# A change to a kernel

A Trainium2 kernel in raw Bass. Each change is traced through the code before it is run; then its result is given, and at the end why.

## The inputs

From the reference program:

~~~python
kernel_name = 'mk_adj_resnorm_d2_adj_r2_66ee2d'
~~~

The reference program's inputs, by name, type and shape:

~~~text
x: float32 [64, 128, 384]
adj: float32 [64, 128, 128]
L0_gnn_Wq: float32 [384, 384]
L0_gnn_bq: float32 [384]
L0_gnn_Wk: float32 [384, 384]
L0_gnn_bk: float32 [384]
L0_gnn_Wv: float32 [384, 384]
L0_gnn_bv: float32 [384]
L0_gnn_beta: float32 []
L1_gnn_W_left: float32 [2, 384, 384]
L1_gnn_W_right: float32 [2, 384, 384]
L1_gnn_W_lin: float32 [2, 384, 384]
L1_gnn_b_lin: float32 [2, 384]
L1_gnn_ln_a: float32 [2, 384]
L1_gnn_ln_b: float32 [2, 384]
~~~

## The kernel

This version passes the check below. Parts that the changes do not touch are left out, as marked.

~~~python
from contextlib import ExitStack
import numpy as np
import concourse.bass as bass
from concourse import mybir
F32 = mybir.dt.float32
F32R = mybir.dt.float32r
ALU = mybir.AluOpType
ACT = mybir.ActivationFunctionType
AX = mybir.AxisListType
P = 128
NB, N, D = 64, 128, 384
H = 12
HD = D // H
GB = 4
G = NB // GB
T = GB * N
DC = D // P
HPC = P // HD
TR = H // HPC
NTR = GB * HPC
L = 2
VW = HD + 1
MASKED = -9000000000000000.0
LN_EPS, L1_EPS, SUM_EPS = 1e-5, 1e-3, 1e-10
def block0_first():
    return [("A", k) for k in range(2 * DC)] + [("B", b) for b in range(GB)]
def attention_step(q):
    units = []
    if q < NTR:
        units.append(("S", q))
    if 0 <= q - 2 < NTR:
        units.append(("T", q - 2))
    if 0 <= q - 3 < NTR:
        units.append(("V", q - 3))
    return units
def block0_alone():
    units = block0_first()
    for q in range(NTR + 3):
        units += attention_step(q)
    return units + [("XL",)] + [("D", c) for c in range(DC)]
def block1_alone():
    units = [("R",)]
    for l in range(L):
        units += [("N", l, k) for k in range(2 * DC)]
        units += [("H", l, b) for b in range(GB)]
        units += [("U", l, 0), ("U", l, 1), ("E", l, 0), ("E", l, 1)]
        units += [("C", l, b) for b in range(GB)]
        units += [("Y", l)]
        if l < L - 1:
            units += [("W", c) for c in range(DC)]
    return units
def both():
    units = [("R",)]
    a = block0_first()
    n0 = [("N", 0, k) for k in range(2 * DC)]
    h0 = [("H", 0, b) for b in range(GB)]
    for x, y in zip(a[:6], n0):
        units += [x, y]
    for x, y in zip(a[6:], h0):
        units += [x, y]
    fill = {
        0: [("U", 0, 0)], 1: [("U", 0, 1)], 2: [("E", 0, 0), ("E", 0, 1)],
        3: [("C", 0, 0)], 4: [("C", 0, 1)], 5: [("C", 0, 2)], 6: [("C", 0, 3), ("Y", 0)],
        9: [("W", 0)], 10: [("W", 1), ("W", 2)],
        12: [("N", 1, 0)], 13: [("N", 1, 1)], 14: [("N", 1, 2)], 15: [("N", 1, 3)],
        16: [("N", 1, 4)], 17: [("N", 1, 5)], 18: [("H", 1, 0), ("XL",)],
    }
    for q in range(NTR + 3):
        units += attention_step(q) + fill.get(q, [])
    units += [("H", 1, 1), ("U", 1, 0), ("H", 1, 2), ("D", 0), ("U", 1, 1), ("E", 1, 0), ("D", 1), ("H", 1, 3),
              ("E", 1, 1), ("D", 2), ("C", 1, 0), ("C", 1, 1), ("C", 1, 2), ("C", 1, 3), ("Y", 1)]
    return units
def graph_blocks(nc, xT_d, xn_d, adj_d, adjT_d, wq_d, wk_d, wv_d, bq_d, bk_d, bv_d, beta_d,
                 wl_d, wr_d, wlin_d, blin_d, lna_col_d, lnb_col_d, lna_d, lnb_d, out_d):
    with ExitStack() as ctx:
        def sb(name, shape, dt=F32):
            return ctx.enter_context(nc.sbuf_tensor(name, shape, dt))
        def bank(name):
            return ctx.enter_context(nc.psum_tensor(name, [P, 512], F32))
        def sem(name):
            return ctx.enter_context(nc.semaphore(name))
# ... lines 82 to 94 left out
        half = sb("half", [P, 2, GB])
        xT = sb("xT", [P, DC, T])
        xn = sb("xn", [P, GB, D])
        adj = sb("adj", [P, GB, N])
        bias = sb("bias", [P, GB, N])
        qkT = sb("qkT", [P, 2, DC, T])
        v = sb("v", [P, GB, H, VW])
        sm = sb("sm", [P, 2, TR, N])
        nmax = sb("nmax", [P, 2, TR])
        pr = sb("pr", [P, 2, TR, N])
        prT = sb("prT", [P, 2, TR, N])
        rden = sb("rden", [P, 2, H])
        att = sb("att", [P, 2, D])
        st0 = sb("st0", [P, GB, 6])
        mv0 = sb("mv0", [P, GB, 2])
        ve0 = sb("ve0", [P, GB])
        rs0 = sb("rs0", [P, GB])
        x1T_hi = sb("x1T_hi", [P, DC, T], F32R)
        x1T_lo = sb("x1T_lo", [P, DC, T], F32R)
        h1T_hi = sb("h1T_hi", [P, DC, T], F32R)
        h1T_lo = sb("h1T_lo", [P, DC, T], F32R)
        hT = sb("hT", [P, DC, T])
        x1 = sb("x1", [P, GB, D])
        adj1 = sb("adj1", [P, 2, GB, N])
# ... lines 119 to 123 left out
        cs = sb("cs", [P, GB, D + 1])
        st1 = sb("st1", [P, GB, 6])
        mv1 = sb("mv1", [P, GB, 2])
        sc = sb("sc", [P, 5, GB])
        stf = sb("stf", [P, GB, 6])
        mvf = sb("mvf", [P, GB, 2])
        rsf = sb("rsf", [P, 2, GB])
        bank_p0, bank_s0, bank_s1, bank_t, bank_o, bank_p1, bank_u, bank_c = (
            bank(n) for n in ("bank_p0", "bank_s0", "bank_s1", "bank_t", "bank_o", "bank_p1", "bank_u", "bank_c"))
        bank_s = [bank_s0, bank_s1]
        d_banks = [bank_t, bank_p0, bank_t]
# ... lines 135 to 138 left out
        w1_hi_done = sem("w1_hi_done")
        w1_lo_done = sem("w1_lo_done")
# ... lines 141 to 146 left out
        st_out = sem("st_out")
        qk_mm = sem("qk_mm")
        qk_sb = sem("qk_sb")
        v_mm = sem("v_mm")
        v_sb = sem("v_sb")
        pen_ok = sem("pen_ok")
        bias_ok = sem("bias_ok")
        s_mm = sem("s_mm")
        s_sb = sem("s_sb")
        nmax_ok = sem("nmax_ok")
        exp_ok = sem("exp_ok")
        pt_mm = sem("pt_mm")
        pt_sb = sem("pt_sb")
        o_mm = sem("o_mm")
# ... lines 161 to 166 left out
        rs0_ok = sem("rs0_ok")
        x1_ok = sem("x1_ok")
        x1T_mm = sem("x1T_mm")
        x1T_hi_ok = sem("x1T_hi_ok")
# ... lines 171 to 174 left out
        n_mm = sem("n_mm")
# ... lines 176 to 187 left out
        sc_ok = sem("sc_ok")
        sd_ok = sem("sd_ok")
        y_ok = sem("y_ok")
        yT_mm = sem("yT_mm")
        h1_ok = sem("h1_ok")
        h1_hi_ok = sem("h1_hi_ok")
# ... lines 194 to 199 left out
        vef_ok = sem("vef_ok")
        rsf_ok = sem("rsf_ok")
        carrier = sem("carrier")
        out_ok = sem("out_ok")
        def some(value):
            return not isinstance(value, int) or value > 0
        def alone(eng):
            eng.sem_inc(carrier, 1)
        block = ctx.enter_context(nc.Block())
        stage = [nT[:, :, 0, 0:D], nT[:, :, 1, 0:D], hT[:, :, 0:D]]
        w1_src = [w[l].rearrange("(c p) n -> p c n", p=P) for l in range(L) for w in (wl_d, wr_d, wlin_d)]
        def over_iterations(eng, unit):
            for u in block0_alone():
                unit(u, 0, None)
            for u in both():
                unit(u, 1, 0)
            with eng.Fori(2, G) as g:
                for u in both():
                    unit(u, g, g - 1)
            for u in block1_alone():
                unit(u, None, G - 1)
        @block.sync
        def _(eng):
            def load_block0(g, at):
                if some(n := g * GB):
                    eng.wait_ge(v_mm, n)
                alone(eng)
                eng.dma_start(xT[:, :, :], xT_d[at]).then_inc(ld_xT, 16)
                if some(n := g * NTR):
                    eng.wait_ge(s_sb, n)
                alone(eng)
                eng.dma_start(adj[:, :, :], adj_d[at]).then_inc(ld_adj, 16)
# ... lines 232 to 248 left out
            def store(h, at):
                eng.wait_ge(out_ok, (h + 1) * GB)
                alone(eng)
                eng.dma_start(out_d[at], cs[:, :, 0:D]).then_inc(st_out, 16)
# ... lines 253 to 286 left out
        def _(eng):
            eng.memset(ident[:, :], 0.0).then_inc(ident_zero, 1)
            eng.memset(half[:, 0, :], -0.5).then_inc(const_done, 1)
            eng.memset(half[:, 1, :], 0.5).then_inc(const_done, 1)
            eng.memset(v[:, :, :, HD:VW], 1.0).then_inc(const_done, 1)
            eng.memset(hl[:, :, D:D + 1], 1.0).then_inc(const_done, 1)
            eng.wait_ge(ident_zero, 1)
            eng.affine_select(out=ident[:, :], in_=ident[:, :], compare_op=ALU.not_equal, fill=1.0,
                              base=0, pattern=[[-1, P]], channel_multiplier=1).then_inc(const_done, 1)
            for i in range(3 * L):
                eng.wait_ge(w1_hi_done, i + 1)
                eng.tensor_tensor(w1_lo[:, i // 3, i % 3, :, :], stage[i % 3],
                                  w1_hi[:, i // 3, i % 3, :, :].bitcast(F32), ALU.subtract).then_inc(w1_lo_done, 1)
            def unit(u, g, h):
                if u[0] == "V" and u[1] % HPC == HPC - 1:
                    b = u[1] // HPC
                    eng.wait_ge(att_ok, g * GB + b + 1)
                    eng.wait_ge(ld_xn, (g + 1) * 16)
                    eng.tensor_tensor(xn[:, b, :], xn[:, b, :], att[:, b % 2, :], ALU.add).then_inc(res0_ok, 1)
                elif u[0] == "XL":
                    eng.wait_ge(ve0_ok, g + 1)
                    if some(n := g * GB):
                        eng.wait_ge(x1_ok, n)
                    eng.tensor_tensor(rs0[:, :], ve0[:, :], half[:, 0, :], ALU.pow).then_inc(rs0_ok, 1)
                elif u[0] == "R":
                    eng.wait_ge(x1T_lo_ok, (h + 1) * DC)
                    if some(n := h * (2 * L)):
                        eng.wait_ge(u_mm, n)
                    eng.tensor_tensor(hT[:, :, :], x1T_hi[:, :, :].bitcast(F32), x1T_lo[:, :, :].bitcast(F32),
                                      ALU.add).then_inc(hT0_ok, 1)
                    eng.wait_ge(ld_adj1, (h + 1) * 32)
                    if some(n := h * (2 * L)):
                        eng.wait_ge(u_sb, n)
                    alone(eng)
                    eng.affine_select(out=tri[:, :, 0, :], in_=adj1[:, 1, :, :], compare_op=ALU.is_ge, fill=0.0,
                                      base=0, pattern=[[0, GB], [-1, N]], channel_multiplier=1).then_inc(tri_ok, 1)
                    eng.affine_select(out=tri[:, :, 1, :], in_=adj1[:, 0, :, :], compare_op=ALU.is_gt, fill=0.0,
                                      base=0, pattern=[[0, GB], [1, N]], channel_multiplier=-1).then_inc(tri_ok, 1)
                    if some(n := h * GB):
                        eng.wait_ge(res1_ok, n)
                    eng.wait_ge(x1_ok, (h + 1) * GB)
                    alone(eng)
                    eng.tensor_copy(x1[:, :, :], xn[:, :, :]).then_inc(x1_kept, 1)
                elif u[0] == "W":
                    c = u[1]
                    eng.wait_ge(h1_hi_ok, h * DC + c + 1)
                    eng.tensor_tensor(h1T_lo[:, c, :], hT[:, c, :], h1T_hi[:, c, :].bitcast(F32),
                                      ALU.subtract).then_inc(h1_lo_ok, 1)
                elif u[0] == "Y":
                    l = u[1]
                    eng.wait_ge(sc_ok, h * (4 * L) + 4 * l + 1)
                    eng.tensor_tensor(sc[:, 1, :], sc[:, 0, :], half[:, 1, :], ALU.pow).then_inc(sd_ok, 1)
                    if l == L - 1:
                        eng.wait_ge(vef_ok, h + 1)
                        eng.tensor_tensor(rsf[:, 1, :], rsf[:, 0, :], half[:, 0, :], ALU.pow).then_inc(rsf_ok, 1)
            eng.wait_ge(const_done, 5)
            over_iterations(eng, unit)
        @block.scalar
        def _(eng):
            for i in range(3 * L):
                eng.wait_ge(ld_w1s[i], 16)
                eng.activation(w1_hi[:, i // 3, i % 3, :, :], stage[i % 3], ACT.Copy).then_inc(w1_hi_done, 1)
                if i == 2:
                    eng.wait_ge(ld_w0, 7 * 16)
            def unit(u, g, h):
                if u[0] == "A":
                    i, c = divmod(u[1], DC)
                    eng.wait_ge(qk_mm, g * (2 * DC) + u[1] + 1)
                    if some(n := g * NTR):
                        eng.wait_ge(s_mm, n)
                    eng.activation(qkT[:, i, c, :], bank_p0[:, :], ACT.Identity,
                                   bias=bqk[:, i, c:c + 1]).then_inc(qk_sb, 1)
                elif u[0] == "S":
                    q = u[1]
                    eng.wait_ge(nmax_ok, g * NTR + q + 1)
                    if some(n := g * NTR + q - 1):
                        eng.wait_ge(pt_mm, n)
                    for j in range(TR):
                        last = eng.activation(pr[:, q % 2, j, :], sm[:, q % 2, j, :], ACT.Exp,
                                              bias=nmax[:, q % 2, j:j + 1])
                    last.then_inc(exp_ok, 1)
                elif u[0] == "T":
                    q = u[1]
                    eng.wait_ge(pt_mm, g * NTR + q + 1)
                    if some(n := g * NTR + q - 1):
                        eng.wait_ge(o_mm, n)
                    eng.activation(prT[:, q % 2, :, :], bank_t[:, 0:TR * N], ACT.Copy).then_inc(pt_sb, 1)
                elif u[0] == "D":
                    c = u[1]
                    eng.wait_ge(x1T_mm, g * DC + c + 1)
                    if some(n := g * (L * GB) + GB - L * GB):
                        eng.wait_ge(hl_mm, n)
                    eng.activation(x1T_hi[:, c, :], d_banks[c][:, :], ACT.Copy).then_inc(x1T_hi_ok, 1)
                elif u[0] == "N":
                    l, k = u[1], u[2]
                    side, c = divmod(k, DC)
# ... lines 383 to 408 left out
        def _(eng):
            def make_bias(g):
                eng.wait_ge(ld_adj, (g + 1) * 16)
                if some(n := g * NTR):
                    eng.wait_ge(s_sb, n)
                eng.tensor_scalar(bias[:, :, :], adj[:, :, :], 0.0, MASKED, ALU.is_le, ALU.mult).then_inc(pen_ok, 1)
                eng.wait_ge(pen_ok, g + 1)
                eng.scalar_tensor_tensor(out=bias[:, :, :], in0=adj[:, :, :], scalar=beta[:, 0:1], in1=bias[:, :, :],
                                         op0=ALU.mult, op1=ALU.add).then_inc(bias_ok, 1)
            def unit(u, g, h):
                if u[0] == "A" and u[1] == 2:
                    make_bias(g)
                elif u[0] == "B":
                    b = u[1]
                    eng.wait_ge(v_mm, g * GB + b + 1)
                    if some(n := g * NTR + HPC * (b + 1) - NTR):
                        eng.wait_ge(o_mm, n)
                    eng.tensor_tensor(v[:, b, :, 0:HD], bank_p0[:, 0:D].rearrange("p (h d) -> p h d", h=H),
                                      bv_b[:, :].rearrange("p (h d) -> p h d", h=H), ALU.add).then_inc(v_sb, 1)
                elif u[0] == "S":
                    q = u[1]
                    b = q // HPC
                    eng.wait_ge(s_mm, g * NTR + q + 1)
                    if some(n := g * NTR + q - 1):
                        eng.wait_ge(exp_ok, n)
                    eng.wait_ge(bias_ok, g + 1)
                    eng.scalar_tensor_tensor(
                        out=sm[:, q % 2, :, :], in0=bank_s[q % 2][:, 0:TR * N].rearrange("p (t n) -> p t n", t=TR),
                        scalar=float(1.0 / np.sqrt(HD)),
                        in1=bias[:, b:b + 1, :].to_broadcast([P, TR, N]), op0=ALU.mult, op1=ALU.add).then_inc(s_sb, 1)
                    eng.wait_ge(s_sb, g * NTR + q + 1)
                    eng.tensor_reduce(nmax[:, q % 2, :], sm[:, q % 2, :, :], AX.X, ALU.max,
                                      negate=True).then_inc(nmax_ok, 1)
                elif u[0] == "V":
                    q = u[1]
                    b = q // HPC
                    if q % HPC == HPC - 1:
                        o = bank_o[:, 0:H * VW].rearrange("p (h d) -> p h d", h=H)
                        eng.wait_ge(o_mm, g * NTR + q + 1)
                        eng.reciprocal(rden[:, b % 2, :], o[:, :, HD]).then_inc(rden_ok, 1)
                        eng.wait_ge(rden_ok, g * GB + b + 1)
                        if some(n := g * GB + b - 1):
                            eng.wait_ge(res0_ok, n)
                        eng.tensor_tensor(att[:, b % 2, :].rearrange("p (h d) -> p h d", h=H), o[:, :, 0:HD],
                                          rden[:, b % 2, :].unsqueeze(2).to_broadcast([P, H, HD]),
                                          ALU.mult).then_inc(att_ok, 1)
                    if b > 0 and q % HPC == 1:
                        stats0(g, b - 1)
                elif u[0] == "XL":
                    stats0(g, GB - 1)
                    for b in range(GB):
                        eng.wait_ge(st0_ok, g * GB + b + 1)
                        alone(eng)
                        last = eng.bn_aggr(mv0[:, b, :], st0[:, b, :])
                    last.then_inc(mv0_ok, 1)
                    eng.wait_ge(mv0_ok, g + 1)
                    eng.tensor_scalar(ve0[:, :], mv0[:, :, 1], LN_EPS, None, ALU.add).then_inc(ve0_ok, 1)
                elif u[0] == "D":
                    c = u[1]
                    if c == 0:
                        eng.wait_ge(rs0_ok, g + 1)
                        for b in range(GB):
                            eng.tensor_scalar(xn[:, b, :], xn[:, b, :], mv0[:, b, 0:1], rs0[:, b:b + 1],
                                              ALU.subtract, ALU.mult).then_inc(x1_ok, 1)
                    eng.wait_ge(x1T_hi_ok, g * DC + c + 1)
                    eng.tensor_tensor(x1T_lo[:, c, :], d_banks[c][:, :], x1T_hi[:, c, :].bitcast(F32),
                                      ALU.subtract).then_inc(x1T_lo_ok, 1)
                elif u[0] == "H":
                    l, b = u[1], u[2]
# ... lines 478 to 500 left out
                    l, b = u[1], u[2]
                    eng.wait_ge(c_sb, h * (GB * L) + GB * l + b + 1)
                    eng.bn_stats(st1[:, b, :], cs[:, b, 0:D]).then_inc(st1_ok, 1)
                elif u[0] == "Y":
                    context_norm(u[1], h)
                elif u[0] == "W":
                    c = u[1]
                    eng.wait_ge(h1_ok, h * DC + c + 1)
                    if some(n := h * (L * GB)):
                        eng.wait_ge(hl_mm, n)
                    eng.tensor_copy(h1T_hi[:, c, :], hT[:, c, :]).then_inc(h1_hi_ok, 1)
            def stats0(g, b):
                eng.wait_ge(res0_ok, g * GB + b + 1)
                eng.bn_stats(st0[:, b, :], xn[:, b, :]).then_inc(st0_ok, 1)
            def context_norm(l, h):
                eng.wait_ge(st1_ok, h * (GB * L) + GB * l + GB)
                alone(eng)
                for b in range(GB):
                    last = eng.bn_aggr(mv1[:, b, :], st1[:, b, :])
                last.then_inc(mv1_ok, 1)
                eng.wait_ge(mv1_ok, h * L + l + 1)
                eng.tensor_scalar(sc[:, 0, :], mv1[:, :, 1], float(D) / (D - 1), None, ALU.mult).then_inc(sc_ok, 1)
                eng.tensor_scalar(sc[:, 2, :], cs[:, :, D], SUM_EPS, None, ALU.add).then_inc(sc_ok, 1)
                eng.wait_ge(sc_ok, h * (4 * L) + 4 * l + 2)
                eng.wait_ge(sd_ok, h * L + l + 1)
                eng.scalar_tensor_tensor(out=sc[:, 3, :], in0=sc[:, 2, :], scalar=L1_EPS, in1=sc[:, 1, :],
                                         op0=ALU.mult, op1=ALU.add).then_inc(sc_ok, 1)
                eng.wait_ge(sc_ok, h * (4 * L) + 4 * l + 3)
                eng.reciprocal(sc[:, 4, :], sc[:, 3, :]).then_inc(sc_ok, 1)
                eng.wait_ge(sc_ok, h * (4 * L) + 4 * l + 4)
                if l < L - 1:
                    for b in range(GB):
                        eng.tensor_scalar(cs[:, b, 0:D], cs[:, b, 0:D], mv1[:, b, 0:1], sc[:, 4, b:b + 1],
                                          ALU.subtract, ALU.mult).then_inc(y_ok, 1)
                    return
                for b in range(GB):
                    eng.scalar_tensor_tensor(out=cs[:, b, 0:D], in0=cs[:, b, 0:D], scalar=mv1[:, b, 0:1],
                                             in1=lna_b[:, :], op0=ALU.subtract, op1=ALU.mult).then_inc(fa_ok, 1)
                for b in range(GB):
                    eng.wait_ge(fa_ok, h * GB + b + 1)
                    eng.scalar_tensor_tensor(out=cs[:, b, 0:D], in0=cs[:, b, 0:D], scalar=sc[:, 4, b:b + 1],
                                             in1=lnb_b[:, :], op0=ALU.mult, op1=ALU.add).then_inc(fb_ok, 1)
                for b in range(GB):
                    eng.wait_ge(fb_ok, h * GB + b + 1)
                    eng.wait_ge(x1_kept, h + 1)
                    eng.scalar_tensor_tensor(out=cs[:, b, 0:D], in0=cs[:, b, 0:D], scalar=0.0,
                                             in1=x1[:, b, :], op0=ALU.max, op1=ALU.add).then_inc(res1_ok, 1)
                for b in range(GB):
                    eng.wait_ge(res1_ok, h * GB + b + 1)
                    eng.bn_stats(stf[:, b, :], cs[:, b, 0:D]).then_inc(stf_ok, 1)
                for b in range(GB):
                    eng.wait_ge(stf_ok, h * GB + b + 1)
                    alone(eng)
                    last = eng.bn_aggr(mvf[:, b, :], stf[:, b, :])
                last.then_inc(mvf_ok, 1)
                eng.wait_ge(mvf_ok, h + 1)
                eng.tensor_scalar(rsf[:, 0, :], mvf[:, :, 1], LN_EPS, None, ALU.add).then_inc(vef_ok, 1)
                eng.wait_ge(rsf_ok, h + 1)
                for b in range(GB):
                    eng.tensor_scalar(cs[:, b, 0:D], cs[:, b, 0:D], mvf[:, b, 0:1], rsf[:, 1, b:b + 1],
                                      ALU.subtract, ALU.mult).then_inc(out_ok, 1)
            eng.wait_ge(ld_w0, 7 * 16)
            eng.wait_ge(ld_w1, 6 * 16)
            over_iterations(eng, unit)
        @block.tensor
        def _(eng):
            def split_product(out, w_hi, w_lo, x_hi, x_lo):
                for c in range(DC):
                    for n, (a, b) in enumerate(((w_hi, x_hi), (w_hi, x_lo), (w_lo, x_hi))):
                        last = eng.matmul(out, a(c), b(c), start=(c == 0 and n == 0), stop=(c == DC - 1 and n == 2))
                return last
            def unit(u, g, h):
                if u[0] == "A":
                    i, m = divmod(u[1], DC)
                    if u[1] == 0:
# ... lines 576 to 592 left out
                    last.then_inc(v_mm, 1)
                elif u[0] == "S":
                    q = u[1]
                    b, j = divmod(q, HPC)
                    rows = slice(j * HD, (j + 1) * HD)
                    eng.wait_ge(qk_sb, (g + 1) * (2 * DC))
                    if some(n := g * NTR + q - 1):
                        eng.wait_ge(s_sb, n)
                    for c in range(TR):
                        last = eng.matmul(bank_s[q % 2][:, c * N:(c + 1) * N], qkT[rows, 0, c, b * N:(b + 1) * N],
                                          qkT[rows, 1, c, b * N:(b + 1) * N], start=True, stop=True)
                    last.then_inc(s_mm, 1)
                elif u[0] == "T":
                    q = u[1]
                    eng.wait_ge(exp_ok, g * NTR + q + 1)
                    if some(n := g * NTR + q):
                        eng.wait_ge(pt_sb, n)
                    if q == 0:
                        if some(n := g * DC):
                            eng.wait_ge(x1T_lo_ok, n)
                    for c in range(TR):
                        last = eng.transpose(bank_t[:, c * N:(c + 1) * N], pr[:, q % 2, c, :], ident[:, :])
                    last.then_inc(pt_mm, 1)
                elif u[0] == "V":
                    q = u[1]
                    b, j = divmod(q, HPC)
                    eng.wait_ge(pt_sb, g * NTR + q + 1)
                    eng.wait_ge(v_sb, g * GB + b + 1)
                    if j == 0:
                        if some(n := g * GB + b):
                            eng.wait_ge(att_ok, n)
                    for c in range(TR):
                        hh = c * HPC + j
                        last = eng.matmul(bank_o[:, hh * VW:(hh + 1) * VW], prT[:, q % 2, c, :], v[:, b, hh, :],
                                          start=True, stop=True)
                    last.then_inc(o_mm, 1)
                elif u[0] == "D":
                    c = u[1]
                    if c == 0:
                        eng.wait_ge(pt_sb, (g + 1) * NTR)
                        eng.wait_ge(v_sb, (g + 1) * GB)
                    if c == 2:
                        eng.wait_ge(x1T_lo_ok, g * DC + 1)
# ... lines 636 to 639 left out
                elif u[0] == "N":
                    l, k = u[1], u[2]
                    side, m = divmod(k, DC)
                    x_hi, x_lo = (x1T_hi, x1T_lo) if l == 0 else (h1T_hi, h1T_lo)
                    if k == 0:
                        if l == 0:
                            eng.wait_ge(x1T_lo_ok, (h + 1) * DC)
# ... lines 647 to 655 left out
                    cols = slice(m * P, (m + 1) * P)
                    split_product(bank_p1[:, :],
                                  lambda c: w1_hi[:, l, side, c, cols], lambda c: w1_lo[:, l, side, c, cols],
                                  lambda c: x_hi[:, c, :], lambda c: x_lo[:, c, :]).then_inc(n_mm, 1)
                elif u[0] == "H":
                    l, b = u[1], u[2]
                    x_hi, x_lo = (x1T_hi, x1T_lo) if l == 0 else (h1T_hi, h1T_lo)
                    if b == 0:
                        eng.wait_ge(n_sb, h * (2 * DC * L) + 2 * DC * (l + 1))
                    else:
                        if some(n := h * (GB * L) + GB * l + b):
                            eng.wait_ge(hl_sb, n)
                    rows = slice(b * N, (b + 1) * N)
                    split_product(bank_p1[:, 0:D],
                                  lambda c: x_hi[:, c, rows], lambda c: x_lo[:, c, rows],
                                  lambda c: w1_hi[:, l, 2, c, :], lambda c: w1_lo[:, l, 2, c, :]).then_inc(hl_mm, 1)
                elif u[0] == "U":
                    l, p = u[1], u[2]
# ... lines 674 to 710 left out
_OUT = ("out_dram", (G, P, GB, D))
def kernel(**inputs):
# ... lines 713 to 719 left out
    def columns(b):
        return b.reshape(DC, P).T
# ... lines 722 to 737 left out
    args = [nc.dram_tensor(k, w.shape, _mybir.dt.from_np(w.dtype), kind="ExternalInput").ap() for k, w in arrays.items()]
    args.append(nc.dram_tensor(_OUT[0], _OUT[1], F32, kind="ExternalOutput").ap())
# ... lines 740 to 744 left out
~~~

## The check

Each version is built for the chip and then run in the instruction-level simulator with its race detector on. The run must end, and the outputs must be finite and agree with the reference within bounds. A version can fail by a data race, a semaphore race, a deadlock, NaN or inf, wrong values, a read of memory that it has not written, or a refusal by the build. The simulator fills memory that was never written with NaN and refuses most reads of bytes that still belong to an earlier tile.

## Change 1, to the kernel above

~~~diff
--- before.py
+++ after.py
@@ -16,8 +16,7 @@
 T = GB * N
 DC = D // P
 HPC = P // HD
-TR = H // HPC
-NTR = GB * HPC
+NQ = GB * DC
 L = 2
 VW = HD + 1
 MASKED = -9000000000000000.0
@@ -26,31 +25,34 @@
     return [("A", k) for k in range(2 * DC)] + [("B", b) for b in range(GB)]
 def attention_step(q):
     units = []
-    if q < NTR:
+    if q % DC == 0 and q < NQ:
+        units.append(("K", q // DC))
+    if q < NQ:
         units.append(("S", q))
-    if 0 <= q - 2 < NTR:
+    if 0 <= q - 2 < NQ:
         units.append(("T", q - 2))
-    if 0 <= q - 3 < NTR:
+    if 0 <= q - 3 < NQ:
         units.append(("V", q - 3))
     return units
+STEPS = NQ + 3
 def block0_alone():
     units = block0_first()
-    for q in range(NTR + 3):
+    for q in range(STEPS):
         units += attention_step(q)
-    return units + [("XL",)] + [("D", c) for c in range(DC)]
+    return units + [("X", 0), ("X", 1)] + [("D", c) for c in range(DC)]
 def block1_alone():
-    units = [("R",)]
+    units = [("F",), ("R",)]
     for l in range(L):
         units += [("N", l, k) for k in range(2 * DC)]
         units += [("H", l, b) for b in range(GB)]
         units += [("U", l, 0), ("U", l, 1), ("E", l, 0), ("E", l, 1)]
         units += [("C", l, b) for b in range(GB)]
-        units += [("Y", l)]
         if l < L - 1:
+            units += [("Y", 0), ("Y", 1), ("Y", 2)]
             units += [("W", c) for c in range(DC)]
     return units
 def both():
-    units = [("R",)]
+    units = [("F",), ("R",)]
     a = block0_first()
     n0 = [("N", 0, k) for k in range(2 * DC)]
     h0 = [("H", 0, b) for b in range(GB)]
@@ -59,16 +61,16 @@
     for x, y in zip(a[6:], h0):
         units += [x, y]
     fill = {
-        0: [("U", 0, 0)], 1: [("U", 0, 1)], 2: [("E", 0, 0), ("E", 0, 1)],
-        3: [("C", 0, 0)], 4: [("C", 0, 1)], 5: [("C", 0, 2)], 6: [("C", 0, 3), ("Y", 0)],
-        9: [("W", 0)], 10: [("W", 1), ("W", 2)],
-        12: [("N", 1, 0)], 13: [("N", 1, 1)], 14: [("N", 1, 2)], 15: [("N", 1, 3)],
-        16: [("N", 1, 4)], 17: [("N", 1, 5)], 18: [("H", 1, 0), ("XL",)],
+        0: [("U", 0, 0)], 1: [("U", 0, 1), ("E", 0, 0)], 2: [("C", 0, 0), ("E", 0, 1)],
+        3: [("C", 0, 1), ("C", 0, 2)], 4: [("C", 0, 3), ("Y", 0)], 5: [("Y", 1)], 6: [("Y", 2)],
+        7: [("W", 0)], 8: [("W", 1), ("W", 2)],
+        9: [("N", 1, 0)], 10: [("N", 1, 1)], 11: [("N", 1, 2)], 12: [("N", 1, 3)], 13: [("N", 1, 4)],
+        14: [("N", 1, 5), ("X", 0), ("H", 1, 0)],
     }
-    for q in range(NTR + 3):
+    for q in range(STEPS):
         units += attention_step(q) + fill.get(q, [])
-    units += [("H", 1, 1), ("U", 1, 0), ("H", 1, 2), ("D", 0), ("U", 1, 1), ("E", 1, 0), ("D", 1), ("H", 1, 3),
-              ("E", 1, 1), ("D", 2), ("C", 1, 0), ("C", 1, 1), ("C", 1, 2), ("C", 1, 3), ("Y", 1)]
+    units += [("U", 1, 0), ("H", 1, 1), ("X", 1), ("H", 1, 2), ("U", 1, 1), ("E", 1, 0), ("H", 1, 3),
+              ("D", 0), ("E", 1, 1), ("C", 1, 0), ("D", 1), ("C", 1, 1), ("D", 2), ("C", 1, 2), ("C", 1, 3)]
     return units
 def graph_blocks(nc, xT_d, xn_d, adj_d, adjT_d, wq_d, wk_d, wv_d, bq_d, bk_d, bv_d, beta_d,
                  wl_d, wr_d, wlin_d, blin_d, lna_col_d, lnb_col_d, lna_d, lnb_d, out_d):
@@ -99,20 +101,19 @@
         bias = sb("bias", [P, GB, N])
         qkT = sb("qkT", [P, 2, DC, T])
         v = sb("v", [P, GB, H, VW])
-        sm = sb("sm", [P, 2, TR, N])
-        nmax = sb("nmax", [P, 2, TR])
-        pr = sb("pr", [P, 2, TR, N])
-        prT = sb("prT", [P, 2, TR, N])
+        kz = sb("kz", [P, 2, DC, HPC, N])
+        sm = sb("sm", [P, 2, HPC, N])
+        nmax = sb("nmax", [P, 2, HPC])
+        pr = sb("pr", [P, 2, HPC, N])
+        prT = sb("prT", [P, 2, HPC, N])
         rden = sb("rden", [P, 2, H])
         att = sb("att", [P, 2, D])
         st0 = sb("st0", [P, GB, 6])
         mv0 = sb("mv0", [P, GB, 2])
         ve0 = sb("ve0", [P, GB])
         rs0 = sb("rs0", [P, GB])
-        x1T_hi = sb("x1T_hi", [P, DC, T], F32R)
-        x1T_lo = sb("x1T_lo", [P, DC, T], F32R)
-        h1T_hi = sb("h1T_hi", [P, DC, T], F32R)
-        h1T_lo = sb("h1T_lo", [P, DC, T], F32R)
+        hT_hi = sb("hT_hi", [P, DC, T], F32R)
+        hT_lo = sb("hT_lo", [P, DC, T], F32R)
         hT = sb("hT", [P, DC, T])
         x1 = sb("x1", [P, GB, D])
         adj1 = sb("adj1", [P, 2, GB, N])
@@ -147,6 +148,8 @@
         st_out = sem("st_out")
         qk_mm = sem("qk_mm")
         qk_sb = sem("qk_sb")
+        kz_zero = sem("kz_zero")
+        kz_ok = sem("kz_ok")
         v_mm = sem("v_mm")
         v_sb = sem("v_sb")
         pen_ok = sem("pen_ok")
@@ -210,14 +213,16 @@
         w1_src = [w[l].rearrange("(c p) n -> p c n", p=P) for l in range(L) for w in (wl_d, wr_d, wlin_d)]
         def over_iterations(eng, unit):
             for u in block0_alone():
-                unit(u, 0, None)
+                unit(u, 0, None, None)
             for u in both():
-                unit(u, 1, 0)
+                if u[0] != "F":
+                    unit(u, 1, 0, None)
             with eng.Fori(2, G) as g:
                 for u in both():
-                    unit(u, g, g - 1)
+                    unit(u, g, g - 1, g - 2)
             for u in block1_alone():
-                unit(u, None, G - 1)
+                unit(u, None, G - 1, G - 2)
+            unit(("F",), None, None, G - 1)
         @block.sync
         def _(eng):
             def load_block0(g, at):
@@ -225,7 +230,7 @@
                     eng.wait_ge(v_mm, n)
                 alone(eng)
                 eng.dma_start(xT[:, :, :], xT_d[at]).then_inc(ld_xT, 16)
-                if some(n := g * NTR):
+                if some(n := g * NQ):
                     eng.wait_ge(s_sb, n)
                 alone(eng)
                 eng.dma_start(adj[:, :, :], adj_d[at]).then_inc(ld_adj, 16)
@@ -293,17 +298,29 @@
             eng.wait_ge(ident_zero, 1)
             eng.affine_select(out=ident[:, :], in_=ident[:, :], compare_op=ALU.not_equal, fill=1.0,
                               base=0, pattern=[[-1, P]], channel_multiplier=1).then_inc(const_done, 1)
+            eng.memset(kz[:, :, :, :, :], 0.0).then_inc(kz_zero, 1)
             for i in range(3 * L):
                 eng.wait_ge(w1_hi_done, i + 1)
                 eng.tensor_tensor(w1_lo[:, i // 3, i % 3, :, :], stage[i % 3],
                                   w1_hi[:, i // 3, i % 3, :, :].bitcast(F32), ALU.subtract).then_inc(w1_lo_done, 1)
-            def unit(u, g, h):
-                if u[0] == "V" and u[1] % HPC == HPC - 1:
-                    b = u[1] // HPC
+            def unit(u, g, h, f):
+                if u[0] == "K":
+                    b = u[1]
+                    eng.wait_ge(qk_sb, (g + 1) * (2 * DC))
+                    if some(n := g * NQ + DC * (b - 1)):
+                        eng.wait_ge(s_mm, n)
+                    if isinstance(g, int) and g == 0:
+                        eng.wait_ge(kz_zero, 1)
+                    alone(eng)
+                    for j in range(HPC):
+                        rows = slice(j * HD, (j + 1) * HD)
+                        eng.tensor_copy(kz[rows, b % 2, :, j, :], qkT[rows, 1, :, b * N:(b + 1) * N]).then_inc(kz_ok, 1)
+                elif u[0] == "V" and u[1] % DC == DC - 1:
+                    b = u[1] // DC
                     eng.wait_ge(att_ok, g * GB + b + 1)
                     eng.wait_ge(ld_xn, (g + 1) * 16)
                     eng.tensor_tensor(xn[:, b, :], xn[:, b, :], att[:, b % 2, :], ALU.add).then_inc(res0_ok, 1)
-                elif u[0] == "XL":
+                elif u[0] == "X" and u[1] == 0:
                     eng.wait_ge(ve0_ok, g + 1)
                     if some(n := g * GB):
                         eng.wait_ge(x1_ok, n)
@@ -312,7 +329,7 @@
                     eng.wait_ge(x1T_lo_ok, (h + 1) * DC)
                     if some(n := h * (2 * L)):
                         eng.wait_ge(u_mm, n)
-                    eng.tensor_tensor(hT[:, :, :], x1T_hi[:, :, :].bitcast(F32), x1T_lo[:, :, :].bitcast(F32),
+                    eng.tensor_tensor(hT[:, :, :], hT_hi[:, :, :].bitcast(F32), hT_lo[:, :, :].bitcast(F32),
                                       ALU.add).then_inc(hT0_ok, 1)
                     eng.wait_ge(ld_adj1, (h + 1) * 32)
                     if some(n := h * (2 * L)):
@@ -330,15 +347,17 @@
                 elif u[0] == "W":
                     c = u[1]
                     eng.wait_ge(h1_hi_ok, h * DC + c + 1)
-                    eng.tensor_tensor(h1T_lo[:, c, :], hT[:, c, :], h1T_hi[:, c, :].bitcast(F32),
+                    eng.tensor_tensor(hT_lo[:, c, :], hT[:, c, :], hT_hi[:, c, :].bitcast(F32),
                                       ALU.subtract).then_inc(h1_lo_ok, 1)
-                elif u[0] == "Y":
-                    l = u[1]
-                    eng.wait_ge(sc_ok, h * (4 * L) + 4 * l + 1)
-                    eng.tensor_tensor(sc[:, 1, :], sc[:, 0, :], half[:, 1, :], ALU.pow).then_inc(sd_ok, 1)
-                    if l == L - 1:
-                        eng.wait_ge(vef_ok, h + 1)
-                        eng.tensor_tensor(rsf[:, 1, :], rsf[:, 0, :], half[:, 0, :], ALU.pow).then_inc(rsf_ok, 1)
+                elif u == ("Y", 0):
+                    sd(0, h)
+                elif u[0] == "F":
+                    sd(L - 1, f)
+                    eng.wait_ge(vef_ok, f + 1)
+                    eng.tensor_tensor(rsf[:, 1, :], rsf[:, 0, :], half[:, 0, :], ALU.pow).then_inc(rsf_ok, 1)
+            def sd(l, h):
+                eng.wait_ge(sc_ok, h * (4 * L) + 4 * l + 1)
+                eng.tensor_tensor(sc[:, 1, :], sc[:, 0, :], half[:, 1, :], ALU.pow).then_inc(sd_ok, 1)
             eng.wait_ge(const_done, 5)
             over_iterations(eng, unit)
         @block.scalar
@@ -348,35 +367,35 @@
                 eng.activation(w1_hi[:, i // 3, i % 3, :, :], stage[i % 3], ACT.Copy).then_inc(w1_hi_done, 1)
                 if i == 2:
                     eng.wait_ge(ld_w0, 7 * 16)
-            def unit(u, g, h):
+            def unit(u, g, h, f):
                 if u[0] == "A":
                     i, c = divmod(u[1], DC)
                     eng.wait_ge(qk_mm, g * (2 * DC) + u[1] + 1)
-                    if some(n := g * NTR):
+                    if some(n := g * NQ):
                         eng.wait_ge(s_mm, n)
                     eng.activation(qkT[:, i, c, :], bank_p0[:, :], ACT.Identity,
                                    bias=bqk[:, i, c:c + 1]).then_inc(qk_sb, 1)
                 elif u[0] == "S":
                     q = u[1]
-                    eng.wait_ge(nmax_ok, g * NTR + q + 1)
-                    if some(n := g * NTR + q - 1):
+                    eng.wait_ge(nmax_ok, g * NQ + q + 1)
+                    if some(n := g * NQ + q - 1):
                         eng.wait_ge(pt_mm, n)
-                    for j in range(TR):
+                    for j in range(HPC):
                         last = eng.activation(pr[:, q % 2, j, :], sm[:, q % 2, j, :], ACT.Exp,
                                               bias=nmax[:, q % 2, j:j + 1])
                     last.then_inc(exp_ok, 1)
                 elif u[0] == "T":
                     q = u[1]
-                    eng.wait_ge(pt_mm, g * NTR + q + 1)
-                    if some(n := g * NTR + q - 1):
+                    eng.wait_ge(pt_mm, g * NQ + q + 1)
+                    if some(n := g * NQ + q - 1):
                         eng.wait_ge(o_mm, n)
-                    eng.activation(prT[:, q % 2, :, :], bank_t[:, 0:TR * N], ACT.Copy).then_inc(pt_sb, 1)
+                    eng.activation(prT[:, q % 2, :, :], bank_t[:, :], ACT.Copy).then_inc(pt_sb, 1)
                 elif u[0] == "D":
                     c = u[1]
                     eng.wait_ge(x1T_mm, g * DC + c + 1)
-                    if some(n := g * (L * GB) + GB - L * GB):
+                    if some(n := g * (L * GB)):
                         eng.wait_ge(hl_mm, n)
-                    eng.activation(x1T_hi[:, c, :], d_banks[c][:, :], ACT.Copy).then_inc(x1T_hi_ok, 1)
+                    eng.activation(hT_hi[:, c, :], d_banks[c][:, :], ACT.Copy).then_inc(x1T_hi_ok, 1)
                 elif u[0] == "N":
                     l, k = u[1], u[2]
                     side, c = divmod(k, DC)
@@ -409,42 +428,42 @@
         def _(eng):
             def make_bias(g):
                 eng.wait_ge(ld_adj, (g + 1) * 16)
-                if some(n := g * NTR):
+                if some(n := g * NQ):
                     eng.wait_ge(s_sb, n)
                 eng.tensor_scalar(bias[:, :, :], adj[:, :, :], 0.0, MASKED, ALU.is_le, ALU.mult).then_inc(pen_ok, 1)
                 eng.wait_ge(pen_ok, g + 1)
                 eng.scalar_tensor_tensor(out=bias[:, :, :], in0=adj[:, :, :], scalar=beta[:, 0:1], in1=bias[:, :, :],
                                          op0=ALU.mult, op1=ALU.add).then_inc(bias_ok, 1)
-            def unit(u, g, h):
+            def unit(u, g, h, f):
                 if u[0] == "A" and u[1] == 2:
                     make_bias(g)
                 elif u[0] == "B":
                     b = u[1]
                     eng.wait_ge(v_mm, g * GB + b + 1)
-                    if some(n := g * NTR + HPC * (b + 1) - NTR):
+                    if some(n := g * NQ + DC * (b + 1) - NQ):
                         eng.wait_ge(o_mm, n)
                     eng.tensor_tensor(v[:, b, :, 0:HD], bank_p0[:, 0:D].rearrange("p (h d) -> p h d", h=H),
                                       bv_b[:, :].rearrange("p (h d) -> p h d", h=H), ALU.add).then_inc(v_sb, 1)
                 elif u[0] == "S":
                     q = u[1]
-                    b = q // HPC
-                    eng.wait_ge(s_mm, g * NTR + q + 1)
-                    if some(n := g * NTR + q - 1):
+                    b = q // DC
+                    eng.wait_ge(s_mm, g * NQ + q + 1)
+                    if some(n := g * NQ + q - 1):
                         eng.wait_ge(exp_ok, n)
                     eng.wait_ge(bias_ok, g + 1)
                     eng.scalar_tensor_tensor(
-                        out=sm[:, q % 2, :, :], in0=bank_s[q % 2][:, 0:TR * N].rearrange("p (t n) -> p t n", t=TR),
+                        out=sm[:, q % 2, :, :], in0=bank_s[q % 2][:, :].rearrange("p (t n) -> p t n", t=HPC),
                         scalar=float(1.0 / np.sqrt(HD)),
-                        in1=bias[:, b:b + 1, :].to_broadcast([P, TR, N]), op0=ALU.mult, op1=ALU.add).then_inc(s_sb, 1)
-                    eng.wait_ge(s_sb, g * NTR + q + 1)
+                        in1=bias[:, b:b + 1, :].to_broadcast([P, HPC, N]), op0=ALU.mult, op1=ALU.add).then_inc(s_sb, 1)
+                    eng.wait_ge(s_sb, g * NQ + q + 1)
                     eng.tensor_reduce(nmax[:, q % 2, :], sm[:, q % 2, :, :], AX.X, ALU.max,
                                       negate=True).then_inc(nmax_ok, 1)
                 elif u[0] == "V":
                     q = u[1]
-                    b = q // HPC
-                    if q % HPC == HPC - 1:
+                    b = q // DC
+                    if q % DC == DC - 1:
                         o = bank_o[:, 0:H * VW].rearrange("p (h d) -> p h d", h=H)
-                        eng.wait_ge(o_mm, g * NTR + q + 1)
+                        eng.wait_ge(o_mm, g * NQ + q + 1)
                         eng.reciprocal(rden[:, b % 2, :], o[:, :, HD]).then_inc(rden_ok, 1)
                         eng.wait_ge(rden_ok, g * GB + b + 1)
                         if some(n := g * GB + b - 1):
@@ -452,9 +471,9 @@
                         eng.tensor_tensor(att[:, b % 2, :].rearrange("p (h d) -> p h d", h=H), o[:, :, 0:HD],
                                           rden[:, b % 2, :].unsqueeze(2).to_broadcast([P, H, HD]),
                                           ALU.mult).then_inc(att_ok, 1)
-                    if b > 0 and q % HPC == 1:
+                    if b > 0 and q % DC == 1:
                         stats0(g, b - 1)
-                elif u[0] == "XL":
+                elif u == ("X", 0):
                     stats0(g, GB - 1)
                     for b in range(GB):
                         eng.wait_ge(st0_ok, g * GB + b + 1)
@@ -463,15 +482,15 @@
                     last.then_inc(mv0_ok, 1)
                     eng.wait_ge(mv0_ok, g + 1)
                     eng.tensor_scalar(ve0[:, :], mv0[:, :, 1], LN_EPS, None, ALU.add).then_inc(ve0_ok, 1)
+                elif u == ("X", 1):
+                    eng.wait_ge(rs0_ok, g + 1)
+                    for b in range(GB):
+                        eng.tensor_scalar(xn[:, b, :], xn[:, b, :], mv0[:, b, 0:1], rs0[:, b:b + 1],
+                                          ALU.subtract, ALU.mult).then_inc(x1_ok, 1)
                 elif u[0] == "D":
                     c = u[1]
-                    if c == 0:
-                        eng.wait_ge(rs0_ok, g + 1)
-                        for b in range(GB):
-                            eng.tensor_scalar(xn[:, b, :], xn[:, b, :], mv0[:, b, 0:1], rs0[:, b:b + 1],
-                                              ALU.subtract, ALU.mult).then_inc(x1_ok, 1)
                     eng.wait_ge(x1T_hi_ok, g * DC + c + 1)
-                    eng.tensor_tensor(x1T_lo[:, c, :], d_banks[c][:, :], x1T_hi[:, c, :].bitcast(F32),
+                    eng.tensor_tensor(hT_lo[:, c, :], d_banks[c][:, :], hT_hi[:, c, :].bitcast(F32),
                                       ALU.subtract).then_inc(x1T_lo_ok, 1)
                 elif u[0] == "H":
                     l, b = u[1], u[2]
@@ -501,18 +520,29 @@
                     l, b = u[1], u[2]
                     eng.wait_ge(c_sb, h * (GB * L) + GB * l + b + 1)
                     eng.bn_stats(st1[:, b, :], cs[:, b, 0:D]).then_inc(st1_ok, 1)
-                elif u[0] == "Y":
-                    context_norm(u[1], h)
+                elif u == ("Y", 0):
+                    context_stats(0, h)
+                elif u == ("Y", 1):
+                    context_scale(0, h)
+                elif u == ("Y", 2):
+                    eng.wait_ge(sc_ok, h * (4 * L) + 4)
+                    for b in range(GB):
+                        eng.tensor_scalar(cs[:, b, 0:D], cs[:, b, 0:D], mv1[:, b, 0:1], sc[:, 4, b:b + 1],
+                                          ALU.subtract, ALU.mult).then_inc(y_ok, 1)
+                elif u[0] == "F":
+                    context_stats(L - 1, f)
+                    context_scale(L - 1, f)
+                    last_norm(f)
                 elif u[0] == "W":
                     c = u[1]
                     eng.wait_ge(h1_ok, h * DC + c + 1)
                     if some(n := h * (L * GB)):
                         eng.wait_ge(hl_mm, n)
-                    eng.tensor_copy(h1T_hi[:, c, :], hT[:, c, :]).then_inc(h1_hi_ok, 1)
+                    eng.tensor_copy(hT_hi[:, c, :], hT[:, c, :]).then_inc(h1_hi_ok, 1)
             def stats0(g, b):
                 eng.wait_ge(res0_ok, g * GB + b + 1)
                 eng.bn_stats(st0[:, b, :], xn[:, b, :]).then_inc(st0_ok, 1)
-            def context_norm(l, h):
+            def context_stats(l, h):
                 eng.wait_ge(st1_ok, h * (GB * L) + GB * l + GB)
                 alone(eng)
                 for b in range(GB):
@@ -521,18 +551,15 @@
                 eng.wait_ge(mv1_ok, h * L + l + 1)
                 eng.tensor_scalar(sc[:, 0, :], mv1[:, :, 1], float(D) / (D - 1), None, ALU.mult).then_inc(sc_ok, 1)
                 eng.tensor_scalar(sc[:, 2, :], cs[:, :, D], SUM_EPS, None, ALU.add).then_inc(sc_ok, 1)
+            def context_scale(l, h):
                 eng.wait_ge(sc_ok, h * (4 * L) + 4 * l + 2)
                 eng.wait_ge(sd_ok, h * L + l + 1)
                 eng.scalar_tensor_tensor(out=sc[:, 3, :], in0=sc[:, 2, :], scalar=L1_EPS, in1=sc[:, 1, :],
                                          op0=ALU.mult, op1=ALU.add).then_inc(sc_ok, 1)
                 eng.wait_ge(sc_ok, h * (4 * L) + 4 * l + 3)
                 eng.reciprocal(sc[:, 4, :], sc[:, 3, :]).then_inc(sc_ok, 1)
-                eng.wait_ge(sc_ok, h * (4 * L) + 4 * l + 4)
-                if l < L - 1:
-                    for b in range(GB):
-                        eng.tensor_scalar(cs[:, b, 0:D], cs[:, b, 0:D], mv1[:, b, 0:1], sc[:, 4, b:b + 1],
-                                          ALU.subtract, ALU.mult).then_inc(y_ok, 1)
-                    return
+            def last_norm(h):
+                eng.wait_ge(sc_ok, (h + 1) * (4 * L))
                 for b in range(GB):
                     eng.scalar_tensor_tensor(out=cs[:, b, 0:D], in0=cs[:, b, 0:D], scalar=mv1[:, b, 0:1],
                                              in1=lna_b[:, :], op0=ALU.subtract, op1=ALU.mult).then_inc(fa_ok, 1)
@@ -569,7 +596,7 @@
                     for n, (a, b) in enumerate(((w_hi, x_hi), (w_hi, x_lo), (w_lo, x_hi))):
                         last = eng.matmul(out, a(c), b(c), start=(c == 0 and n == 0), stop=(c == DC - 1 and n == 2))
                 return last
-            def unit(u, g, h):
+            def unit(u, g, h, f):
                 if u[0] == "A":
                     i, m = divmod(u[1], DC)
                     if u[1] == 0:
@@ -593,43 +620,40 @@
                     last.then_inc(v_mm, 1)
                 elif u[0] == "S":
                     q = u[1]
-                    b, j = divmod(q, HPC)
-                    rows = slice(j * HD, (j + 1) * HD)
-                    eng.wait_ge(qk_sb, (g + 1) * (2 * DC))
-                    if some(n := g * NTR + q - 1):
+                    b, c = divmod(q, DC)
+                    eng.wait_ge(kz_ok, g * (GB * HPC) + HPC * (b + 1))
+                    if some(n := g * NQ + q - 1):
                         eng.wait_ge(s_sb, n)
-                    for c in range(TR):
-                        last = eng.matmul(bank_s[q % 2][:, c * N:(c + 1) * N], qkT[rows, 0, c, b * N:(b + 1) * N],
-                                          qkT[rows, 1, c, b * N:(b + 1) * N], start=True, stop=True)
-                    last.then_inc(s_mm, 1)
+                    eng.matmul(bank_s[q % 2][:, :], qkT[:, 0, c, b * N:(b + 1) * N], kz[:, b % 2, c, :, :],
+                               start=True, stop=True).then_inc(s_mm, 1)
                 elif u[0] == "T":
                     q = u[1]
-                    eng.wait_ge(exp_ok, g * NTR + q + 1)
-                    if some(n := g * NTR + q):
+                    eng.wait_ge(exp_ok, g * NQ + q + 1)
+                    if some(n := g * NQ + q):
                         eng.wait_ge(pt_sb, n)
                     if q == 0:
                         if some(n := g * DC):
                             eng.wait_ge(x1T_lo_ok, n)
-                    for c in range(TR):
+                    for c in range(HPC):
                         last = eng.transpose(bank_t[:, c * N:(c + 1) * N], pr[:, q % 2, c, :], ident[:, :])
                     last.then_inc(pt_mm, 1)
                 elif u[0] == "V":
                     q = u[1]
-                    b, j = divmod(q, HPC)
-                    eng.wait_ge(pt_sb, g * NTR + q + 1)
+                    b, c = divmod(q, DC)
+                    eng.wait_ge(pt_sb, g * NQ + q + 1)
                     eng.wait_ge(v_sb, g * GB + b + 1)
-                    if j == 0:
+                    if c == 0:
                         if some(n := g * GB + b):
                             eng.wait_ge(att_ok, n)
-                    for c in range(TR):
+                    for j in range(HPC):
                         hh = c * HPC + j
-                        last = eng.matmul(bank_o[:, hh * VW:(hh + 1) * VW], prT[:, q % 2, c, :], v[:, b, hh, :],
+                        last = eng.matmul(bank_o[:, hh * VW:(hh + 1) * VW], prT[:, q % 2, j, :], v[:, b, hh, :],
                                           start=True, stop=True)
                     last.then_inc(o_mm, 1)
                 elif u[0] == "D":
                     c = u[1]
                     if c == 0:
-                        eng.wait_ge(pt_sb, (g + 1) * NTR)
+                        eng.wait_ge(pt_sb, (g + 1) * NQ)
                         eng.wait_ge(v_sb, (g + 1) * GB)
                     if c == 2:
                         eng.wait_ge(x1T_lo_ok, g * DC + 1)
@@ -640,7 +664,6 @@
                 elif u[0] == "N":
                     l, k = u[1], u[2]
                     side, m = divmod(k, DC)
-                    x_hi, x_lo = (x1T_hi, x1T_lo) if l == 0 else (h1T_hi, h1T_lo)
                     if k == 0:
                         if l == 0:
                             eng.wait_ge(x1T_lo_ok, (h + 1) * DC)
@@ -656,10 +679,9 @@
                     cols = slice(m * P, (m + 1) * P)
                     split_product(bank_p1[:, :],
                                   lambda c: w1_hi[:, l, side, c, cols], lambda c: w1_lo[:, l, side, c, cols],
-                                  lambda c: x_hi[:, c, :], lambda c: x_lo[:, c, :]).then_inc(n_mm, 1)
+                                  lambda c: hT_hi[:, c, :], lambda c: hT_lo[:, c, :]).then_inc(n_mm, 1)
                 elif u[0] == "H":
                     l, b = u[1], u[2]
-                    x_hi, x_lo = (x1T_hi, x1T_lo) if l == 0 else (h1T_hi, h1T_lo)
                     if b == 0:
                         eng.wait_ge(n_sb, h * (2 * DC * L) + 2 * DC * (l + 1))
                     else:
@@ -667,7 +689,7 @@
                             eng.wait_ge(hl_sb, n)
                     rows = slice(b * N, (b + 1) * N)
                     split_product(bank_p1[:, 0:D],
-                                  lambda c: x_hi[:, c, rows], lambda c: x_lo[:, c, rows],
+                                  lambda c: hT_hi[:, c, rows], lambda c: hT_lo[:, c, rows],
                                   lambda c: w1_hi[:, l, 2, c, :], lambda c: w1_lo[:, l, 2, c, :]).then_inc(hl_mm, 1)
                 elif u[0] == "U":
                     l, p = u[1], u[2]
~~~

### Trace

1. Hunks in order.
- Constants: `NQ = GB*DC` = 12 replaces `TR` and `NTR` (16). DC=3, HPC=4, HD=32.
- Schedules: new "K" at q=0,3,6,9; "XL" becomes X0 and X1; "Y" becomes Y0, Y1, Y2 and a deferred "F"; `fill` and the tail are reordered.
- Buffers: new `kz` [P,2,3,4,128]; `sm/nmax/pr/prT` widen to HPC; `x1T_*` and `h1T_*` merge into `hT_hi/hT_lo`.
- Semaphores `kz_zero`, `kz_ok`; `over_iterations` passes `f`.
- Sync: the `adj` load waits `s_sb` ≥ g*NQ.
- GpSimd: `kz` memset, K copies, R and W on the merged buffers, `sd`, F.
- Scalar: counts on NQ; D writes `hT_hi` and waits `hl_mm` ≥ 8g.
- Vector: counts, X1, Y split, F, W writes `hT_hi`.
- Tensor: S is one matmul on `kz`; T and V loop over HPC; N and H read `hT_hi/lo`.

2. Partly left out: kernel, load_block1, load_xn, the sync unit, Scalar N to C, Vector H to C, Tensor A, B, D, U, C, W. The verdict rests on the printed lines.

3. Space. Removed: two [P,3,512] fp32 buffers, 12288 B. Added: `kz` 2·3·4·128·4 = 12288 B, three buffers at 1024 B more each, `nmax` 8 B. Net growth is about 3 KiB and the total cannot be formed. The S matmul writes 512 fp32 columns, one bank. T writes 4×128 = 512 columns of `bank_t`. `bank_o` still holds 12·33 = 396 columns.

4. `kz` values. The memset zeroes all of it. K writes `kz[rows j, b%2, :, j, :]` from `qkT[rows,1,:,b*N:(b+1)*N]`, starting at partitions 0, 32, 64, 96, the same on both sides, SBUF to SBUF. Contraction over 128 rows of chunk c gives, in column block j, the scores of head c·4+j, since the other rows are zero. V uses `hh = c*HPC+j` with `prT[:, q%2, j, :]`, which matches.

5. `kz` ordering.
- Memset before copies: `wait_ge(kz_zero, 1)` at g=0.
- Copy after `qkT`: `qk_sb` ≥ 6(g+1).
- Matmul after copy: `kz_ok` ≥ 16g+4(b+1); g=0,b=0 needs 4, g=15,b=3 needs 256 = 16·16.
- Slot reuse: K(b) must follow the S of b−2, count 12g+3(b−1). g=0,b=2 waits 3. g=1,b=0 waits 9, the end of b=2 of g=0. g=1,b=1 waits 12. All agree.
- Tensor S dropped its `qk_sb` wait. Is `qkT[:,0]` still ordered? The `kz_ok` copies come after `qk_sb` ≥ 6(g+1), so the chain carries it.

6. Does Scalar A(g+1) overwrite `qkT` under a K read? It waits `s_mm` ≥ 12(g+1). S(11) waited `kz_ok` ≥ 16(g+1), so all K copies have completed first.

7. Attention counts. S, T and V each increment once per q, 12 per group. Vector B waits 12g+3(b+1)−12, the last V of b in group g−1. `stats0(g,b-1)` at q%3==1: q=4 waits `res0_ok` ≥ 4g+1, made by GpSimd V(2), which needs `att_ok` from Vector V(2), earlier in list order. `att_ok` at c==0 guards `bank_o`. The attention units wait backwards in the common list, but for Scalar S(q), whose `pt_mm` wait needs T(q−2), listed after S(q) in the same step; Tensor T(q−2) does not need Scalar S(q).

8. Merged buffers, D write. `hT_hi` of block 0 group g must not overwrite what layer 1 of h=g−1 reads. Scalar D waits `hl_mm` ≥ 8g = 8(h+1), all H matmuls of h. The Trainium skill, "PSUM — Partial Sum Buffer", states that matmuls start and complete in program order, so the N(1,·) reads are done too. H(1,3) precedes D0 in the tail, so no cycle forms. Vector's `hT_lo` write follows through `x1T_hi_ok`. GpSimd W's read of `hT_hi` and write of `hT_lo` precede D provided layer-1 N waits on `h1_lo_ok`; that wait is left out.

9. Merged buffers, W write on Vector. `tensor_copy(hT_hi[:, c, :], hT[:, c, :])` now overwrites what N(0,·), H(0,·) and GpSimd R read. Its printed waits are `h1_ok` ≥ 3h+c+1 and `hl_mm` ≥ 8h. The second is unchanged and covers only the previous group: at h=0 it is skipped, whereas H(0,3) is count 8h+4. Is the gap closed by a chain?
- Vector's H unit (left out) sits before W in the list; Tensor H waits `hl_sb` per b.
- `h1_ok` is incremented in left-out lines; names `y_ok`, `yT_mm`, `h1_ok` and the buffer `hT` indicate it follows Y2.
- Y2 needs `sc_ok` ≥ 8h+4, which needs `st1_ok` ≥ 8h+4, which needs `c_sb` ≥ 8h+4, C(0,3).
- `context_stats` runs on Vector itself, so W's copy comes after that wait.
C(0,3) is issued on Tensor after H(0,3) in both schedules. Any `c_sb` count following C's matmul therefore implies H(0,3) and N(0,·) have completed. The printed chain closes the matmul reads up to that left-out increment.

10. The R read of `hT_hi/lo` on GpSimd. `context_scale(0,h)` on Vector waits `sd_ok` ≥ 2h+1, incremented by GpSimd's Y0 after R in its queue. Completion of R is signalled by `hT0_ok`, whose waiter is left out; `h1_ok` marks a rewrite of `hT`, which R wrote, so the passing data flow already needs R before `h1_ok`. GpSimd W waits `h1_hi_ok` before it writes `hT_lo`.

11. F placement. F(f) runs at the head of trip h=f+1; trip 1 skips it; `block1_alone` runs F(14), the last call F(15): 16 in all. `sc_ok` order on Vector: Y0,Y1 of h (8h+1..4), F(h) (8h+5..8), then Y0 of h+1. `sd(1,f)` waits 8f+5; `context_scale(1,f)` waits `sd_ok` ≥ 2f+2; `last_norm` waits 8(f+1). `mv1_ok` keeps the same order.

12. Can F deadlock? `last_norm(f)` waits `x1_kept` ≥ f+1, from R of the previous trip. R(h) waits `res1_ok` ≥ 4h before it overwrites `x1`; F(h−1) makes that count and precedes R on GpSimd. GpSimd F waits `vef_ok`, Vector then waits `rsf_ok`; no cycle. `store(h)` waits `out_ok` ≥ 4(h+1), now produced one trip later. The sync body is left out and unchanged. A load for trip g+1 queued after `store(g−1)` is not needed by F, which waits on no load semaphore. `cs` reuse by C(0,·) is guarded in left-out lines; the store does not depend on C(0,·).

13. X1. The normalisation keeps `rs0_ok` ≥ g+1 and precedes D0 in both schedules; `x1_ok` counts stay at 4 per group. Y2 keeps `sc_ok` ≥ 8h+4. Y0(h+1) rewrites `mv1` after `last_norm(h)` reads it; its `st1_ok` wait and the `fa_ok` waits lie between.

14. Weighing. No printed line yields a certain fault. The riskiest new access is Vector W's write to `hT_hi`, with a stale `hl_mm` wait; it is closed by `wait_ge(st1_ok, h*(GB*L)+GB*l+GB)` and `h1_ok`, through links partly left out. Next come about 3 KiB of growth against an unknown total, and left-out waits around the deferred F. The forecast is a pass, with a data race the likeliest alternative.

Verdict before the run: it passes the check (chance of passing: 62 in 100).

### Result

The version failed with a data race.

~~~text
RaceCondition: Serialization hazard (Pool instruction with Q7 core 2 reading SBUF partitions 32-47 then Pool instruction with Q7 core 0 reading SBUF partitions 32-47): the earlier instruction is Pool instruction #18 and engine Pool is only synchronized with Pool instructions through #15 when the current instruction issues; two Q7 cores both reading, or both writing, the same 16 SBUF partitions at the same time can corrupt data and hang the Pool engine (seen on trn2 hardware). Make the Pool engine wait for the earlier instruction's completion before it issues the current one.
Earlier instruction:
I-187 :  PL TensorTensor wait:S[w1_hi_done]>=6 out=[dt.float32r@w1_lo_set+5760:[[6912, 128], [1, 1152]]] in=[dt.float32@hT_set:[[1536, 128], [512, 3], [1, 384]], dt.float32@w1_hi_set+5760:[[6912, 128], [1, 1152]]] op=AluOpType.subtract  update:S[w1_lo_done]++1
Current instruction:
I-193 :  PL TensorCopy out=[dt.float32@kz_set+98432:[[3072, 32], [512, 3], [1, 128]]] in=[dt.float32@qkT_set+99840:[[3072, 32], [512, 3], [1, 128]]]  update:S[kz_ok]++1
~~~

## Trying a fix

The message sets Pool #18, the last `w1_lo` subtraction, against K(0)'s copy for `j`=1. #18 starts at partition 0, so its core 2 reads partitions 32-47; the copy starts at 32, so its core 0 reads them. The waits before the copy reach only #15. The change's `kz[rows, ...]` copies set this off; `kz_zero` precedes the subtractions. The same gap exists at K(0) after R's `x1_kept` copy, K(2) after V(2), and K(3) after V(5) or W(2). Each needs the last full-width Pool instruction's completion. Waiting inside K keeps the copies. Full-width work after K is already ordered: the `sc_ok`, `h1_hi_ok` or `att_ok` it awaits follows a Vector S whose `s_mm` implies the needed `kz_ok`.

~~~diff
--- before.py
+++ after.py
@@ -312,4 +312,12 @@
                     if isinstance(g, int) and g == 0:
                         eng.wait_ge(kz_zero, 1)
+                        eng.wait_ge(w1_lo_done, 3 * L)
+                    else:
+                        eng.wait_ge(x1_kept, g)
+                    if b >= 2:
+                        eng.wait_ge(res0_ok, g * GB + b - 1)
+                    if b == GB - 1:
+                        if some(n := g * DC):
+                            eng.wait_ge(h1_lo_ok, n)
                     alone(eng)
                     for j in range(HPC):
~~~

`w1_lo_done` ≥ 6 covers #18; `x1_kept` ≥ g covers R; `res0_ok` ≥ 4g+1 and 4g+2 cover V(2) and V(5); `h1_lo_ok` ≥ 3g covers W(2). All these increments come from Pool instructions earlier in its own queue, so no cycle forms and no space is added. A wrong count would deadlock or leave the race. The larger risk is a hidden fault in the merged buffers or deferred F, whose guards are partly left out; a pass is likelier. Chance of passing: 74 in 100.

The patched version passed the check.

The run confirms that the four added waits satisfy the check, though the patched version was not run on a chip. They cure the fault and keep the 32-partition copies on GpSimd. What they give up is overlap between a K unit and full-width Pool work before it. `x1_kept` ≥ g is also repeated needlessly at K(1) to K(3). No run tested the waits one by one.

## Why change 1 failed

What decides the case is the message's rule that two Q7 cores must not both read, or both write, the same 16 partitions at once. The Trainium skill, "GPSIMD Engine Reference", agrees that consecutive Pool instructions are no barrier between cores. Before the change, the printed Pool instructions after the `w1_lo` loop spanned all 128 partitions, so each core kept to its own 16. On trn2 whether the cores meet depends on timing.

The trace in hindsight. Step 4 visited the copies and noted "starting at partitions 0, 32, 64, 96, the same on both sides, SBUF to SBUF", taking that as enough. Step 5 then checked only the bytes of `kz` and `qkT`. Of K's neighbours on GpSimd, only the `kz` memset was checked against K. The printed code shows the `w1_lo` loop before `over_iterations` with only `eng.wait_ge(const_done, 5)` issued between them, no GpSimd wait on `w1_lo_done`, and the K copies as the only printed Pool operands narrower than 128 partitions. That warranted a question about cross-core order, asked again at each later K unit.

The counts in steps 3, 5, 7 and 11 recount correctly. Step 14's "No printed line yields a certain fault" is false: the counts that K(2) awaits on `qk_sb` and `s_mm` were already reached before V(2) issued on GpSimd, so by the printed lines nothing holds K(2)'s copies until V(2) is complete. Step 14 named Vector W's `hT_hi` write as riskiest; the message reports another pair, and the patched version passed with that write unchanged.

To carry over. When a change adds a GpSimd compute instruction with an operand whose start partition differs from those of other GpSimd instructions, list the earlier and later ones that may be in flight with it. Find the pairs in which two different cores, counted from each operand's start partition, would both read or both write the same 16 partitions. For each such pair check that the later instruction waits, directly or through a chain, for the earlier one's completion, even where the two share no tensor.
